# A change to a kernel

A Trainium2 kernel in raw Bass. Each change is traced through the code before it is run; then its result is given, and at the end why.

## The inputs

From the reference program:

~~~python
kernel_name = 'mk_flamingo_gated_d2_seqx_r8_19c38b'
~~~

The reference program's inputs, by name, type and shape:

~~~text
x: float32 [8, 128, 512]
ctx_4096: float32 [8, 128, 512]
mask_1x1xSxS2_ff0: float32 [1, 1, 128, 128]
g_xattn: float32 [2]
g_ffn: float32 [2]
L0_xattn_q_proj_w: float32 [4096, 512]
L0_xattn_k_proj_w: float32 [1024, 512]
L0_xattn_v_proj_w: float32 [1024, 512]
L0_xattn_o_proj_w: float32 [512, 4096]
L0_xattn_q_norm_w: float32 [128]
L0_xattn_k_norm_w: float32 [128]
L0_ffn_up: float32 [16, 32, 128]
L0_ffn_down: float32 [16, 128, 32]
L0_ffn_perm: int32 [512]
L1_xattn_Wt: float32 [128, 128]
L1_xattn_Wp: float32 [128, 128]
L1_xattn_Wg: float32 [128, 128]
L1_xattn_Wz: float32 [128, 16]
L1_xattn_gn_w: float32 [128]
L1_xattn_gn_b: float32 [128]
L1_ffn_gate_w: float32 [8, 512]
L1_ffn_gate_b: float32 [8]
L1_ffn_expert_w: float32 [8, 512, 512]
L1_ffn_expert_b: float32 [8, 512]
~~~

## The kernel

This version passes the check below. Parts that the changes do not touch are left out, as marked.

~~~python
from contextlib import ExitStack
import concourse.bass as bass
from concourse.bass import IndirectOffsetOnAxis
from concourse import mybir
F32 = mybir.dt.float32
F32R = mybir.dt.float32r
I32 = mybir.dt.int32
ALU = mybir.AluOpType
ACT = mybir.ActivationFunctionType
LN_EXP_SET = "natural_log_exp_and_others"
AX_X = mybir.AxisListType.X
P = 128
B = 8
HB = B // 2
D = 512
KT = D // P
# ... lines 17 to 20 left out
E = 8
# ... lines 22 to 32 left out
SLOTS = 6
# ... lines 34 to 36 left out
QTOK = 2 * P
HALVES = ((0, HB), (HB, B))
THIRDS = ((0, HB), (HB, HB + 2), (HB + 2, B))
# ... lines 40 to 46 left out
def newton_rsqrt(eng, sem, count, half, seed, tmp, out, three_halves):
# ... lines 48 to 51 left out
    eng.tensor_tensor(tmp, three_halves[:, 0:tmp.shape[1]], tmp, ALU.subtract).then_inc(sem, 1)
# ... lines 53 to 58 left out
def updates_with_stats(dve, s, update, updated, bn_done, mv_done, xval_done, groups):
    for lo, hi in groups:
        for i in range(lo, hi + 2):
            if i < hi:
                update(i).then_inc(updated, 1)
            if lo + 1 <= i <= hi:
                dve.wait_ge(updated, i)
                dve.bn_stats(s.bn[:, i - 1, :], s.x[:, i - 1, :]).then_inc(bn_done, 1)
            if i >= lo + 2:
                dve.wait_ge(bn_done, i - 1)
                dve.bn_aggr(s.mv[:, i - 2, :], s.bn[:, i - 2, :]).then_inc(mv_done, 1)
        layernorm_var(dve, s, mv_done, hi, slice(lo, hi)).then_inc(xval_done, 1)
# ... lines 71 to 73 left out
def layernorm_var(dve, s, step, count, cols):
    dve.wait_ge(step, count)
    return dve.tensor_scalar(s.xval[:, cols], s.mv[:, cols, 1], EPS, 0.5, ALU.add, ALU.mult)
# ... lines 77 to 81 left out
    def sem(self, name):
        self.sems.append(self.nc.alloc_semaphore(name))
        return self.sems[-1]
# ... lines 85 to 87 left out
def project_kv(nc, d, s):
    with ExitStack() as ctx:
# ... lines 90 to 135 left out
        kv_ps = s.ps[0:3]
        kT_ps = s.ps[3:5]
        xT_ps = s.ps[5:7]
# ... lines 139 to 144 left out
        def _(sp):
# ... lines 146 to 149 left out
            for dst, src in ((s.ident[:, :], d.ident), (qw[:, :], d.qw), (kw[:, :], d.kw),
# ... lines 151 to 154 left out
            for dst, src in ((s.up[:, :, :], d.up), (s.down[:, :], d.down), (s.perm_col[:, :], d.perm_col),
                             (s.wt[:, :], d.wt), (s.wzT[:, :], d.wzT), (s.wgT[:, :], d.wgT), (s.wpT[:, :], d.wpT),
                             (s.group_mean[:, :], d.group_mean), (s.gn_w[:, :], d.gn_w), (s.gn_b[:, :], d.gn_b)):
# ... lines 158 to 227 left out
        def _(pool):
            pool.memset(s.c15[:, :], 1.5).then_inc(s.c15_set, 1)
            pool.wait_ge(s.c15_set, 1)
            for i in range(NK):
                pool.wait_ge(sumsq_done, i + 1)
                reached(pool, rstd_done, i)
                pool.tensor_scalar(val[:, i % 2, :], ss[:, i % 2, :], 0.5 / P, 0.5 * EPS, ALU.mult, ALU.add)\
# ... lines 235 to 244 left out
        def _(dve):
            dve.memset(s.eps[:, :], EPS).then_inc(s.eps_set, 1)
            def split_w(w, kts):
                for kt in kts:
# ... lines 249 to 256 left out
                    dve.tensor_tensor(w_lo[:, w % 2, kt, :], w_raw[:, w % 2, kt, :],
                                      w_hi[:, w % 2, kt, :].bitcast(F32), ALU.subtract).then_inc(w_lo_done, 1)
            for kt in range(KT):
                split_w(0, [kt])
                dve.wait_ge(ctx_hi_done, kt + 1)
                dve.tensor_tensor(ctx_lo[:, kt, 0:HALF], ctx_raw[:, kt, 0:HALF], ctx_hi[:, kt, 0:HALF].bitcast(F32),
                                  ALU.subtract).then_inc(ctx_lo_done, 1)
            dve.wait_ge(small_ld, 16 * 5)
            dve.tensor_tensor(qkw[:, :], qw[:, :], kw[:, :], ALU.mult).then_inc(qkw_done, 1)
            for kt in range(KT):
                dve.wait_ge(ctx_hi_done, KT + kt + 1)
                dve.tensor_tensor(ctx_lo[:, kt, HALF:T], ctx_raw[:, kt, HALF:T], ctx_hi[:, kt, HALF:T].bitcast(F32),
                                  ALU.subtract).then_inc(ctx_lo_done, 1)
            dve.wait_ge(qkw_done, 1)
            for i in range(NU):
# ... lines 272 to 294 left out
                if i == HB + B:
                    dve.wait_ge(stats_step, 2 * B)
                    dve.tensor_scalar(xval[:, :], mv[:, :, 1], EPS, 0.5, ALU.add, ALU.mult).then_inc(xval_done, 1)
                if XT0 - 1 <= i < XT0 - 1 + B:
# ... lines 299 to 301 left out
                    dve.tensor_scalar(xln[:, n % 2, :], s.x[:, n, :], mv[:, n, 0:1], xrstd[:, n:n + 1],
                                      ALU.subtract, ALU.mult).then_inc(xln_done, 1)
                if XT0 <= i < XT0 + B:
                    n = i - XT0
                    dve.wait_ge(xT_hi_done, n + 1)
                    dve.tensor_tensor(s.xT_lo[:, :, n * P:(n + 1) * P], blocks(xT_ps[n % 2][:, :]),
                                      s.xT_hi[:, :, n * P:(n + 1) * P].bitcast(F32), ALU.subtract)\
                        .then_inc(xT_lo_done, 1)
        @block.tensor
        def _(pe):
            for i in range(NU):
# ... lines 313 to 318 left out
                tok = slice(b * P, (b + 1) * P)
                for kt in range(KT):
# ... lines 321 to 324 left out
                    hi, lo = w_hi[:, w % 2, kt, :], w_lo[:, w % 2, kt, :]
                    pe.matmul(kv_ps[i % 3][:, :], ctx_hi[:, kt, tok], hi, start=(kt == 0), stop=False)
                    pe.matmul(kv_ps[i % 3][:, :], ctx_lo[:, kt, tok], hi, start=False, stop=False)
                    last = pe.matmul(kv_ps[i % 3][:, :], ctx_hi[:, kt, tok], lo, start=False, stop=(kt == KT - 1))
                last.then_inc(kv_done, 1)
                if 2 <= i < NK + 2:
# ... lines 331 to 335 left out
                    for h in range(HG):
                        last = pe.transpose(kT_ps[n % 2][:, h * P:(h + 1) * P], k_sb[:, n % 2, h * P:(h + 1) * P],
                                            s.ident[:, :])
                    last.then_inc(kT_done, 1)
                if XT0 <= i < XT0 + B:
# ... lines 341 to 343 left out
                    for kt in range(KT):
                        last = pe.transpose(xT_ps[n % 2][:, kt * P:(kt + 1) * P], xln[:, n % 2, kt * P:(kt + 1) * P],
                                            s.ident[:, :])
# ... lines 347 to 349 left out
def attention(nc, d, s, block):
    with ExitStack() as ctx:
# ... lines 352 to 404 left out
        xT_ps, z_ps = [s.ps[i] for i in (0, 1, 4, 5)], [s.ps[i] for i in (0, 3, 0, 1)]
        def after(u, b, g, last):
            return isinstance(g, int) and g == G - 1 and b == last
        q_ps, o_ps = s.ps[0:2], s.ps[2:4]
        ss_ps, s_ps, pT_ps, oT_ps = s.ps[4], s.ps[5], s.ps[6], s.ps[7]
# ... lines 410 to 430 left out
        LN2_LAST = {HB - 1: slice(0, HB), HB + 1: slice(HB, HB + 2), B - 1: slice(HB + 2, B)}
        C45 = LN2_LAST[HB + 1]
        def unit_of(b):
            return b // HB, b % HB, slice(b // HB * HALF, (b // HB + 1) * HALF)
        @block.sync
        def _(sp):
# ... lines 437 to 469 left out
            for dst, src in ((s.gate_w[:, :, :], d.gate_w), (s.gate_b[:, :], d.gate_b), (s.eid[:, :], d.eid),
# ... lines 471 to 481 left out
        def _(act):
# ... lines 483 to 563 left out
            def copy_z(*bs):
                for n in bs:
# ... lines 566 to 579 left out
        def _(pool):
            def v_split(u, b, g, odd):
                pool.wait_ge(v_hi_done, u + 1)
                pool.tensor_tensor(v_lo[:, b % 4, :], v_raw[:, b, :], v_hi[:, b % 4, :].bitcast(F32), ALU.subtract)\
# ... lines 584 to 588 left out
            def wq_split(kt):
                def stage(u, b, g, odd):
# ... lines 591 to 593 left out
                    pool.tensor_tensor(wq_lo[odd][:, kt, :], wq_raw[:, kt, :], wq_hi[odd][:, kt, :].bitcast(F32),
                                       ALU.subtract).then_inc(wq_lo_done, 1)
                return stage
            def wo_split(h):
                def stage(u, b, g, odd):
# ... lines 599 to 601 left out
                    pool.tensor_tensor(wo_lo[odd][:, h, :], wo_raw[:, h, :], wo_hi[odd][:, h, :].bitcast(F32),
                                       ALU.subtract).then_inc(wo_lo_done, 1)
# ... lines 604 to 614 left out
            def normalise_x(n):
                pool.tensor_scalar(xln2[:, n, :], s.x[:, n, :], mv[:, n, 0:1], s.xrstd[:, n:n + 1],
                                   ALU.subtract, ALU.mult).then_inc(xln_done[0], 1)
# ... lines 618 to 638 left out
        def _(dve):
            dve.memset(qeps[:, :], P * EPS).then_inc(qeps_set, 1)
            dve.memset(s.ones[:, :], 1.0).then_inc(s.ones_set, 1)
# ... lines 642 to 644 left out
            dve.tensor_copy(s.ones_r[:, :], s.ones[:, :]).then_inc(s.ones_set, 1)
            for k in range(EXTRA):
                dve.memset(s.steps[:, k:k + 1], float(P * (k + 1))).then_inc(s.ones_set, 1)
            dve.tensor_reduce(same[:, :], s.ident[:, :].rearrange("p (q t) -> p t q", t=ROWS), axis=AX_X, op=ALU.add)\
# ... lines 649 to 652 left out
            def oT_split(u, b, g, odd):
                dve.wait_ge(oT_hi_done, u + 1)
                dve.tensor_tensor(oT_lo[:, :], oT_ps[:, :], oT_hi[:, :].bitcast(F32), ALU.subtract)\
                    .then_inc(oT_lo_done, 1)
            def mask_max(u, b, g, odd):
# ... lines 658 to 662 left out
                for h in range(HG):
                    cols = slice(h * P, (h + 1) * P)
                    last = dve.scalar_tensor_tensor(out=p_sb[:, b % 2, cols], in0=s_ps[:, cols],
                                                    scalar=rstd[:, c, h * HB + bb:h * HB + bb + 1], in1=mask[:, :],
                                                    op0=ALU.mult, op1=ALU.add)
# ... lines 668 to 671 left out
            def pick_sums(u, b, g, odd):
# ... lines 673 to 682 left out
                dve.tensor_reduce(ss[:, c, :], picked[:, :, :], axis=AX_X, op=ALU.add).then_inc(sumsq_done, 1)
            def q_half(u, b, g, odd):
# ... lines 685 to 689 left out
                dve.tensor_scalar(val[:, c, :], ss[:, c, :], 0.5, 0.5 * P * EPS, ALU.mult, ALU.add).then_inc(half_done, 1)
# ... lines 691 to 694 left out
            def pT_split(u, b, g, odd):
                dve.wait_ge(pT_hi_done, u + 1)
                dve.tensor_tensor(pT_lo[:, :], pT_ps[:, :], pT_hi[:, :].bitcast(F32), ALU.subtract)\
                    .then_inc(pT_lo_done, 1)
            def accumulate(u, b, g, odd):
                dve.wait_ge(o_done, u + 1)
                reached(dve, acc_done, u)
                dve.scalar_tensor_tensor(out=s.x[:, b, :], in0=o_ps[b % 2][:, :], scalar=s.tgates[:, 0:1],
                                         in1=s.x[:, b, :], op0=ALU.mult, op1=ALU.add).then_inc(acc_done, 1)
# ... lines 704 to 709 left out
            def split_bias(u, b, g, odd):
                if isinstance(g, int) and g == 0 and b == B - 1:
                    dve.wait_ge(s.exp_b_split, 1)
                    dve.tensor_tensor(s.exp_b_lo[:, :], s.exp_b[:, :], s.exp_b_hi[:, :].bitcast(F32), ALU.subtract)\
# ... lines 714 to 720 left out
            def normalise_ln2(u, b, g, odd):
                if after(u, b, g, HB - 1):
# ... lines 723 to 725 left out
                    for n in (2, 3):
                        dve.tensor_scalar(xln2[:, n, :], s.x[:, n, :], mv[:, n, 0:1], s.xrstd[:, n:n + 1],
                                          ALU.subtract, ALU.mult).then_inc(xln_done[1], 1)
            def normalise_ln2_45(u, b, g, odd):
                if after(u, b, g, HB + 1):
                    dve.wait_ge(xrstd_done, 2)
                    for n in (HB, HB + 1):
                        dve.tensor_scalar(xln2[:, n, :], s.x[:, n, :], mv[:, n, 0:1], s.xrstd[:, n:n + 1],
                                          ALU.subtract, ALU.mult).then_inc(xln_done[1], 1)
# ... lines 735 to 743 left out
        def _(pe):
# ... lines 745 to 754 left out
            def q_proj(u, b, g, odd):
# ... lines 756 to 758 left out
                head = slice(h * P, (h + 1) * P)
                for kt in range(KT):
                    if b == 0 and not (isinstance(g, int) and g == 0):
                        pe.wait_ge(wq_lo_done, 4 * g - 3 + kt)
                    hi, lo = wq_hi[odd][:, kt, head], wq_lo[odd][:, kt, head]
                    xh, xl = s.xT_hi[:, kt, toks], s.xT_lo[:, kt, toks]
                    pe.matmul(q_ps[b % 2][:, :], hi, xh, start=(kt == 0), stop=False)
                    pe.matmul(q_ps[b % 2][:, :], hi, xl, start=False, stop=False)
                    last = pe.matmul(q_ps[b % 2][:, :], lo, xh, start=False, stop=(kt == KT - 1))
                last.then_inc(q_done, 1)
            def sum_squares(u, b, g, odd):
# ... lines 770 to 775 left out
                for q in range(P // ROWS):
                    last = pe.matmul(ss_ps[q * ROWS:(q + 1) * ROWS, :], s.ones[:, 0:ROWS], heads[:, :, :, q, :],
                                     start=True, stop=True)
                last.then_inc(ss_done, 1)
            def p_transpose(u, b, g, odd):
                pe.wait_ge(p_done, u + 1)
                reached(pe, pT_lo_done, u)
                for h in range(HG):
                    last = pe.transpose(pT_ps[:, h * P:(h + 1) * P], p_sb[:, b % 2, h * P:(h + 1) * P],
                                        s.ident[:, :])
# ... lines 786 to 808 left out
            def transpose_x(u, b, g, odd):
                if after(u, b, g, HB - 1):
# ... lines 811 to 815 left out
                    for n in range(HB):
                        pe.wait_ge(xln_done[n // 2], n % 2 + 1)
                        for kt in range(KT):
                            last = pe.transpose(xT_ps[n][:, kt * P:(kt + 1) * P], xln2[:, n, kt * P:(kt + 1) * P],
                                                s.ident[:, :])
                        last.then_inc(xT_done, 1)
            def transpose_x45(u, b, g, odd):
                if after(u, b, g, HB + 1):
                    pe.wait_ge(xT_copied[1], 3)
                    pe.wait_ge(xT_copied[0], 1)
                    for n in (HB, HB + 1):
                        pe.wait_ge(xln_done[1], n - 1)
                        for kt in range(KT):
                            last = pe.transpose(xT_ps[n - 2][:, kt * P:(kt + 1) * P], xln2[:, n, kt * P:(kt + 1) * P],
                                                s.ident[:, :])
# ... lines 831 to 852 left out
                [(scores, 0), (sum_squares, 4), (z01, 0), (p_transpose, -1), (z2, -1), (transpose_x45, -4), (o_proj, -2),
                 (transpose_x, -4), (values, -1), (z3, -1)])
def middle(nc, d, s, block):
    with ExitStack() as ctx:
        m = Mem(nc, ctx)
        mv, xval, xseed, xtmp, xrstd = s.mv, s.xval, s.xseed, s.xtmp, s.xrstd
        xshift = m.sb("xshift3", [P, B])
        hid, xln2 = s.hid, s.hid
        xT, yU, xg, yT = s.xT2, s.yU, s.xg, s.yT
        mT = s.mT
        zbn = m.sb("zbn", [P, B, 6])
        xln3, negm, yvar, yu = (m.sb(n, [P, B]) for n in ("xln3_ln", "neg_mean3", "yvar", "yu"))
        dev = m.sb("dev", [P, B])
        ctx_res, xln, prod = s.ctx_res, s.xln3, s.prod
        row, att, yval = m.sb("att_row", [P, B]), m.sb("att", [P, B]), m.sb("yval", [P, B])
        yln, yseed, ytmp, yrstd = (m.sb(n, [P, B]) for n in ("yln", "yseed", "ytmp", "yrstd"))
        xval_done, xln_ln, xseed_done = s.xval2_done, s.xln2_ln, s.xseed2_done
        newton, xrstd_done = s.xnewton2, s.xrstd2_done
        xln_done, xT_done, xT_copied = s.xln2_done, s.xT2_done, s.xT2_copied
        ctx_nat_ld = s.ctx_nat_ld
        xT_stored = [m.sem(f"xT2_stored{c}") for c in range(3)]
        gathered = [m.sem(f"xg_gathered{n}") for n in range(3 * KT)]
# ... lines 875 to 881 stand in the diff
        dev_step, gvar_done, gvar_copied = m.sem("dev_step"), m.sem("gvar_done"), m.sem("gvar_copied")
        col_step = m.sem("col_step")
        y_done, x_done, xval3_done = m.sem("y_done"), m.sem("x2_done"), m.sem("xval3_done")
        bn_done, mv_done = m.sem("bn3_done"), m.sem("mv3_done")
        xln3_ln, xseed3_done, xrstd3_done = m.sem("xln3_ln"), m.sem("xseed3_done"), m.sem("xrstd3_done")
        newton4, negm_done = m.sem("newton_y"), m.sem("neg_mean3_done")
        newton3, xshift3_done, xln3_done = m.sem("newton3"), m.sem("xshift3_done"), m.sem("xln3_done")
        p_done, row_done, att_done = m.sem("pp_done"), m.sem("row_done"), m.sem("att_done")
        att_step, yval_done = m.sem("att_step"), m.sem("yval_done")
        yln_done, yseed_done, yrstd_done = m.sem("yln_done"), m.sem("yseed_done"), m.sem("yrstd_done")
        res_done, ctx_scaled, centred = m.sem("res_done"), m.sem("ctx_scaled"), m.sem("centred")
        s.res_done, s.centred, s.row_done, s.p_done, s.att_done = res_done, centred, row_done, p_done, att_done
        s.g_copied3, s.yrstd_done, s.xln3_done = g_copied, yrstd_done, xln3_done
        xT_ps, z_ps = {6: s.ps[0], 7: s.ps[1]}, {4: s.ps[6], 5: s.ps[7], 6: s.ps[2], 7: s.ps[3]}
        up_ps = [s.pairs[i] for i in (3, 2, 1)]
        yT_ps, g_ps = s.ps[0:2], s.ps[6:8]
        y_ps, p_ps, sm_ps = [s.ps[i] for i in (0, 2, 3)], [s.ps[i] for i in (4, 5, 0, 2)], s.ps[1]
# ... lines 899 to 904 stand in the diff
            q, jt = divmod(k - KT, KT)
            return jt, slice(HALF + q * QTOK, HALF + (q + 1) * QTOK)
        def hidden(k, j):
            if k < KT:
                return hid[:, 4 * (k % 2) + 2 * j:4 * (k % 2) + 2 * j + 2, :]
            return hid[:, 2 * (k % 4):2 * (k % 4) + 2, :].rearrange("p a (c n) -> p (a c) n", n=QTOK)[:, 2 * j:2 * j + 2, :]
        def hidden_free(k):
            return 0 if k < 2 else k - 1 if k < KT else (k - KT) // 2 + 3 if k < 2 * KT else k - 3
        @block.sync
        def _(sp):
            for pair in range(HB):
                c = (0, 0, 1, 2)[pair]
                by_act, by_dve = ((2, 0), (3, 1), (4, 2), (0, 4))[pair]
                reached(sp, xT_copied[1], by_act)
                reached(sp, xT_copied[0], by_dve)
                lo = THIRDS[c][0] * P
# ... lines 921 to 930 stand in the diff
            for e in (4, 5, 0, 1, 2, 3):
                sp.dma_start(s.exp_w[:, e, :, :], d.exp_w[e]).then_inc(s.exp_ld[e // 2], 16)
        @block.scalar
        def _(act):
            def copy_z(b):
                act.wait_ge(z_done, b + 1)
                act.activation(s.z[:, b, :], z_ps[b][:, :], ACT.Copy).then_inc(z_copied[1], 1)
            copy_z(4)
            copy_z(5)
            act.wait_ge(xval_done, 3)
            act.activation(xtmp[:, C67], xval[:, C67], ACT.Ln, scale=2.0).then_inc(xln_ln, 1)
            act.wait_ge(xln_ln, 3)
            act.activation(xseed[:, C67], xtmp[:, C67], ACT.Exp, scale=-0.5).then_inc(xseed_done, 1)
            copy_z(6)
            def copy_g(b):
                act.wait_ge(g_done, b + 1)
                act.activation(s.g[:, b, :], g_ps[b % 2][:, :], ACT.Copy).then_inc(g_copied, 1)
            def seed3(c):
                cols = slice(*THIRDS[c])
                act.wait_ge(mv_done, THIRDS[c][1])
                reached(act, xrstd3_done, c)
# ... lines 952 to 960 stand in the diff
            act.preload_act_table(ACT.Gelu)
            for k in range(PACKS):
                toks = pack(k)[1]
                if k < 2:
                    act.wait_ge(xT_done, HB + 2 + 2 * k)
                reached(act, down_done, hidden_free(k))
                for j in range(2):
                    act.wait_ge(up_done, 4 * k + 2 * j + 2)
                    act.activation(hidden(k, j), up_ps[(2 * k + j) % 3][:, :, 0:toks.stop - toks.start], ACT.Gelu)\
                        .then_inc(gelu_done, 1)
            act.preload_act_table_set(LN_EXP_SET)
            def centre(*bs):
# ... lines 973 to 992 stand in the diff
            act.activation(yseed[:, :], yln[:, :], ACT.Exp, scale=-0.5).then_inc(yseed_done, 1)
        @block.gpsimd
        def _(pool):
            def scale_ctx(bs):
                for b in bs:
                    pool.tensor_scalar(ctx_res[:, b, :], s.ctx_nat[:, b, :], s.tgates[:, 1:2], s.tb[:, 0:1],
                                       ALU.mult, ALU.add).then_inc(ctx_scaled, 1)
            def scatter(c, jt):
                lo, hi = THIRDS[c]
                pool.wait_ge(yT_copied, c * KT + jt + 1)
                pool.indirect_dma_start(out=d.yT_scr[c],
                                        out_offset=IndirectOffsetOnAxis(ap=s.perm_col[:, jt:jt + 1], axis=0),
                                        in_=yT[:, jt, lo * P:hi * P], in_offset=None).then_inc(scattered[c], 16)
            def rstd3(c):
                cols = slice(*THIRDS[c])
                pool.wait_ge(xseed3_done, c + 1)
                pool.wait_ge(xval3_done, c + 1)
                newton_rsqrt(pool, newton3, 3 * c, xval[:, cols], xseed[:, cols], xtmp[:, cols], xrstd[:, cols],
                             s.c15).then_inc(xrstd3_done, 1)
                pool.wait_ge(xrstd3_done, c + 1)
                pool.wait_ge(negm_done, c + 1)
                pool.tensor_tensor(xshift[:, cols], negm[:, cols], xrstd[:, cols], ALU.mult).then_inc(xshift3_done, 1)
            def add_ctx(*bs):
                for b in bs:
                    pool.wait_ge(ctx_scaled, b + 1)
                    pool.wait_ge(x_done, b + 1)
                    pool.tensor_tensor(ctx_res[:, b, :], s.x[:, b, :], ctx_res[:, b, :], ALU.add).then_inc(res_done, 1)
            def gather(c):
                lo, hi = THIRDS[c]
                pool.wait_ge(xT_stored[c], 16 * (hi - lo) // 2)
                for jt in range(KT):
                    pool.indirect_dma_start(out=xg[:, jt, lo * P:hi * P], out_offset=None, in_=d.xT_scr[c],
# ... lines 1025 to 1029 left out
            pool.wait_ge(col_step, 2)
# ... lines 1031 to 1050 left out
        def _(dve):
# ... lines 1052 to 1054 left out
            def normalise2(b):
                dve.tensor_scalar(xln2[:, b, :], s.x[:, b, :], mv[:, b, 0:1], xrstd[:, b:b + 1],
                                  ALU.subtract, ALU.mult).then_inc(xln_done[1], 1)
# ... lines 1058 to 1060 left out
            def z_stats(b):
# ... lines 1062 to 1064 left out
                dve.bn_aggr(s.zmv[:, b, :], zbn[:, b, :]).then_inc(zmv_done, 1)
            dve.tensor_tensor(s.tw[:, :], s.gn_w[:, :], s.tgates[:, 1:2], ALU.mult).then_inc(col_step, 1)
            dve.tensor_tensor(s.tb[:, :], s.gn_b[:, :], s.tgates[:, 1:2], ALU.mult).then_inc(col_step, 1)
# ... lines 1068 to 1072 left out
            normalise2(7)
            copy_z(7)
            copy_xT(6)
            copy_xT(7)
            z_stats(0)
            for k in range(PACKS):
                jt, toks = pack(k)
                dve.wait_ge(down_done, k + 1)
                dve.tensor_copy(yT[:, jt, toks], yT_ps[k % 2][:, 0:toks.stop - toks.start]).then_inc(yT_copied, 1)
                if k < B - 1:
                    z_stats(k + 1)
            def update_x(b):
                dve.wait_ge(y_done, b + 1)
                return dve.scalar_tensor_tensor(out=s.x[:, b, :], in0=y_ps[b % 3][:, :], scalar=s.tgates[:, 2:3],
                                                in1=s.x[:, b, :], op0=ALU.mult, op1=ALU.add)
            def negate_mean(c):
                cols = slice(*THIRDS[c])
                dve.tensor_scalar(negm[:, cols], mv[:, cols, 0], -1.0, None, ALU.mult).then_inc(negm_done, 1)
            def product(b):
                dve.wait_ge(p_done, b + 1)
                reached(dve, row_done, b - 1)
                dve.wait_ge(g_copied, b + 1)
# ... lines 1095 to 1123 stand in the diff
                product(b)
            dve.wait_ge(att_done, 1)
            dve.wait_ge(gvar_copied, 1)
            dve.tensor_tensor(yu[:, :], att_ps[:, 0:B], s.gvar[:, :], ALU.mult).then_inc(att_step, 1)
            dve.wait_ge(att_step, 1)
            dve.tensor_tensor(yvar[:, :], att_ps[:, 0:B], yu[:, :], ALU.mult).then_inc(att_step, 1)
            dve.tensor_scalar(att[:, :], att_ps[:, 0:B], 16.0, s.tw[:, 0:1], ALU.mult, ALU.mult).then_inc(att_step, 1)
            dve.wait_ge(att_step, 2)
            dve.tensor_scalar(yval[:, :], yvar[:, :], EPS, 0.5, ALU.add, ALU.mult).then_inc(yval_done, 1)
            dve.wait_ge(yseed_done, 1)
            dve.wait_ge(yval_done, 1)
            newton_rsqrt(dve, newton4, 0, yval[:, :], yseed[:, :], ytmp[:, :], yrstd[:, :], s.c15).then_inc(yrstd_done, 1)
            dve.wait_ge(yrstd_done, 1)
            dve.wait_ge(att_step, 3)
            dve.tensor_tensor(s.a_col[:, :], att[:, :], yrstd[:, :], ALU.mult).then_inc(s.a_done, 1)
        @block.tensor
        def _(pe):
            def z_product(b):
                pe.matmul(z_ps[b][:, :], mT[:, :], s.ctx_nat[:, b, :], start=True, stop=True).then_inc(z_done, 1)
            def g_product(b):
# ... lines 1144 to 1150 stand in the diff
                                        yU[:, kt, b * P:(b + 1) * P], s.ident[:, :])
                last.then_inc(y_done, 1)
            def p_product(b):
                pe.wait_ge(xln3_done, b + 1)
                if b in (2, 3):
                    pe.wait_ge(x_done, b + 5)
                reached(pe, row_done, b - 3)
                pe.matmul(p_ps[b % 4][:, :], s.wpT[:, :], xln[:, b % HB, :], start=True, stop=True)\
                    .then_inc(p_done, 1)
            pe.wait_ge(s.pT_lo_done, UNITS)
            z_product(4)
            pe.wait_ge(s.oT_lo_done, UNITS)
            z_product(5)
            pe.wait_ge(s.acc_done, UNITS)
            z_product(6)
            z_product(7)
            def transpose_x(b):
                pe.wait_ge(xln_done[1], b - 1)
                pe.wait_ge(s.z_copied[1], b - 3)
                for kt in range(KT):
                    last = pe.transpose(xT_ps[b][:, kt * P:(kt + 1) * P], xln2[:, b, kt * P:(kt + 1) * P], s.ident[:, :])
                last.then_inc(xT_done, 1)
            def up(k):
                jt, toks = pack(k)
                pe.wait_ge(gathered[jt if k < KT else k], 16)
                for i in range(HG):
# ... lines 1177 to 1186 left out
                    rows = slice(FD * i, FD * (i + 1))
                    pe.matmul(up_ps[(2 * k + i // 2) % 3][:, i % 2, 0:toks.stop - toks.start], s.up[rows, jt, :],
                              xg[rows, jt, toks], start=True, stop=True).then_inc(up_done, 1)
            def down(k):
                jt, toks = pack(k)
                pe.wait_ge(gelu_done, 2 * (k + 1))
                reached(pe, yT_copied, k - 1)
                if k < 2:
                    pe.wait_ge(xT_copied[0], k + 3)
                for i in range(HG):
                    hh = HG * jt + i
                    last = pe.matmul(yT_ps[k % 2][FD * i:FD * (i + 1), 0:toks.stop - toks.start],
                                     s.down[:, hh * FD:(hh + 1) * FD], hidden(k, i // 2)[:, i % 2, :],
                                     start=True, stop=True)
                last.then_inc(down_done, 1)
            up(0)
            transpose_x(6)
            transpose_x(7)
            for k in range(1, PACKS):
                up(k)
                down(k - 1)
            down(PACKS - 1)
# ... lines 1209 to 1234 stand in the diff
                p_product(b)
            pe.wait_ge(row_done, B)
            pe.matmul(att_ps[:, 0:B], s.group_mean[:, :], row[:, :], start=True, stop=True).then_inc(att_done, 1)
def experts(nc, d, s, block):
    with ExitStack() as ctx:
        m = Mem(nc, ctx)
        mv, xval, xrow = s.mv, s.xval, s.xrow
        xseed, xtmp, xln4 = m.sb("xseed4", [P, B]), m.sb("xtmp4", [P, B]), m.sb("xln4_ln", [P, B])
        logit, top = m.sb("logit", [P, B, E]), m.sb("top", [P, B])
        cand, first = m.sb("cand", [P, B, E]), m.sb("first", [P, B])
        hot, hot_sum = m.sb("hot", [P, B, E]), m.sb("hot_sum", [P, 2, E])
        place, pos = m.sb("place", [P, B, E]), m.sb("pos", [P, B])
        pos_i = m.sb("pos_i", [P, B], I32)
        fuller, tiles = m.sb("fuller", [P, E, EXTRA]), m.sb("tiles", [P, E])
        below, end = m.sb("below", [P, E, E]), m.sb("end", [P, E])
        past, begin = m.sb("past", [P, EXTRA, E]), m.sb("begin", [P, EXTRA])
        tile_e, tile_row = m.sb("tile_e", [P, EXTRA]), m.sb("tile_row", [P, EXTRA])
        tile_i, row_i = m.sb("tile_i", [P, EXTRA], I32), m.sb("row_i", [P, EXTRA], I32)
        x3T, gateT = s.x3T, m.sb("gateT", [P, 2, HALF])
        xs, xn, xsT_hi, xsT_lo = s.xs, s.xn, s.xsT_hi, s.xsT_lo
        x3_done, bn_done, mv_done = m.sem("x3_done"), m.sem("bn4_done"), m.sem("mv4_done")
        gateT_done, gateT_copied = m.sem("gateT_done"), m.sem("gateT_copied")
# ... lines 1257 to 1263 left out
        scattered, xs_ld = m.sem("scattered"), [m.sem(f"xs_ld{i}") for i in range(SLOTS)]
# ... lines 1265 to 1270 left out
        x3T_ps, logit_ps = [s.ps[i] for i in (2, 3, 4, 5)], (s.ps[1], s.ps[0])
        gateT_ps = rank_ps = s.ps[6:8]
        xsT_ps, y_ps = [s.ps[i] for i in (4, 5)], [s.ps[i] for i in (0, 2, 3)]
        count_ps = s.ps[1]
        warm_ps = s.ps[6]
# ... lines 1276 to 1284 left out
        def _(sp):
# ... lines 1286 to 1288 left out
            sp.wait_ge(scattered, 16 * B)
# ... lines 1290 to 1304 left out
        def _(act):
            def seed(c):
                cols = slice(c * HB, (c + 1) * HB)
                act.wait_ge(mv_done, HB * (c + 1))
# ... lines 1309 to 1353 left out
        def _(pool):
            def rstd(c):
                cols = slice(c * HB, (c + 1) * HB)
# ... lines 1357 to 1360 left out
            def scatter(c):
                pool.wait_ge(xshift_done, c + 1)
                pool.wait_ge(pos_done, c + 1)
                for b in range(c * HB, (c + 1) * HB):
                    pool.indirect_dma_start(out=d.sorted_rows, out_offset=IndirectOffsetOnAxis(ap=pos_i[:, b:b + 1], axis=0),
                                            in_=xrow[:, b, :], in_offset=None).then_inc(scattered, 16)
# ... lines 1367 to 1381 left out
        def _(dve):
            over = lambda ap, n=HB: ap.unsqueeze(1).to_broadcast([P, n, E])
            def update(b):
                dve.wait_ge(s.res_done, b + 1)
                dve.scalar_tensor_tensor(out=xrow[:, b, 0:D], in0=s.z[:, b, :], scalar=s.a_col[:, b:b + 1],
                                         in1=s.ctx_res[:, b, :], op0=ALU.mult, op1=ALU.add).then_inc(x3_done, 1)
            def stats(b):
                dve.wait_ge(x3_done, b + 1)
                dve.bn_stats(s.bn[:, b, :], xrow[:, b, 0:D]).then_inc(bn_done, 1)
            def aggregate(b):
                dve.wait_ge(bn_done, b + 1)
                dve.bn_aggr(mv[:, b, :], s.bn[:, b, :]).then_inc(mv_done, 1)
            def shift(c):
                dve.wait_ge(xrstd_done, c + 1)
                cols = slice(c * HB, (c + 1) * HB)
                dve.scalar_tensor_tensor(out=xrow[:, cols, SHIFT], in0=mv[:, cols, 0], scalar=-1.0, in1=xrow[:, cols, RSTD],
                                         op0=ALU.mult, op1=ALU.mult).then_inc(xshift_done, 1)
            def choose(c):
                cols, n = slice(c * HB, (c + 1) * HB), 5 * c
# ... lines 1401 to 1405 left out
                dve.tensor_tensor(logit[:, cols, :], logit[:, cols, :], over(s.gate_b[:, :]), ALU.add).then_inc(gate_step, 1)
# ... lines 1407 to 1412 left out
                dve.scalar_tensor_tensor(out=cand[:, cols, :], in0=cand[:, cols, :], scalar=float(E),
                                         in1=over(s.eid[:, :]), op0=ALU.mult, op1=ALU.add).then_inc(gate_step, 1)
# ... lines 1415 to 1420 left out
                dve.tensor_reduce(hot_sum[:, c, :], hot[:, cols, :].rearrange("p b e -> p e b"), axis=AX_X, op=ALU.add)\
                    .then_inc(hot_summed, 1)
            def position(c):
                cols = slice(c * HB, (c + 1) * HB)
                dve.wait_ge(rank_done, c + 1)
                dve.tensor_tensor(place[:, cols, :], rank_ps[c][:, 0:HB * E].rearrange("p (b e) -> p b e", b=HB),
                                  over(s.base[:, :]), ALU.add).then_inc(place_step, 1)
# ... lines 1428 to 1430 left out
                dve.tensor_reduce(pos[:, cols], place[:, cols, :], axis=AX_X, op=ALU.add).then_inc(pos_summed, 1)
                dve.wait_ge(pos_summed, c + 1)
                dve.tensor_copy(pos_i[:, cols], pos[:, cols]).then_inc(pos_done, 1)
            def half_var(c):
                dve.wait_ge(mv_done, HB * (c + 1))
                dve.tensor_scalar(xval[:, c * HB:(c + 1) * HB], mv[:, c * HB:(c + 1) * HB, 1], EPS, 0.5, ALU.add, ALU.mult)\
                    .then_inc(xval_done, 1)
            def list_tiles():
# ... lines 1439 to 1442 left out
                dve.tensor_reduce(tiles[:, :], fuller[:, :, :], axis=AX_X, op=ALU.add).then_inc(list_step, 1)
# ... lines 1444 to 1447 left out
                dve.tensor_reduce(end[:, :], below[:, :, :], axis=AX_X, op=ALU.add).then_inc(list_step, 1)
# ... lines 1449 to 1452 left out
                dve.tensor_reduce(tile_e[:, :], past[:, :, 0:E - 1], axis=AX_X, op=ALU.add).then_inc(list_step, 1)
# ... lines 1454 to 1456 left out
                dve.tensor_reduce(begin[:, :], past[:, :, 0:E - 1], axis=AX_X, op=ALU.add).then_inc(list_step, 1)
                dve.tensor_copy(tile_i[:, :], tile_e[:, :]).then_inc(tile_done, 1)
                dve.scalar_tensor_tensor(out=tile_row[:, :], in0=tile_e[:, :], scalar=float(T), in1=s.extra_row[:, :],
                                         op0=ALU.mult, op1=ALU.add).then_inc(list_step, 1)
                dve.wait_ge(list_step, 9)
                dve.scalar_tensor_tensor(out=tile_row[:, :], in0=begin[:, :], scalar=-float(P), in1=tile_row[:, :],
                                         op0=ALU.mult, op1=ALU.add).then_inc(list_step, 1)
                dve.wait_ge(list_step, 10)
                dve.tensor_copy(row_i[:, :], tile_row[:, :]).then_inc(tile_done, 1)
            def split_w(n):
                e = ORDER[n]
                for kt in range(KT):
                    dve.wait_ge(w_hi_done, KT * n + kt + 1)
                    dve.tensor_tensor(s.ew_lo[:, e, kt, :], s.exp_w[:, e, kt, :], s.ew_hi[:, e, kt, :].bitcast(F32),
                                      ALU.subtract).then_inc(w_lo_done, 1)
# ... lines 1472 to 1511 left out
            def split_x(t):
                dve.wait_ge(xsT_hi_done, t + 1)
                dve.tensor_tensor(xsT_lo[:, t % 2, :], xsT_ps[t % 2][:, :], xsT_hi[:, t % 2, :].bitcast(F32),
                                  ALU.subtract).then_inc(xsT_lo_done, 1)
            def add_y(t):
                slot = t % SLOTS
                dve.wait_ge(y_done, t + 1)
                dve.scalar_tensor_tensor(out=xs[:, slot, 0:D], in0=y_ps[t % 3][:, :], scalar=s.tgates[:, 3:4],
                                         in1=xs[:, slot, 0:D], op0=ALU.mult, op1=ALU.add).then_inc(res_done, 1)
# ... lines 1521 to 1525 left out
        def _(pe):
            def transpose_x3(b):
                pe.wait_ge(x3_done, b + 1)
                reached(pe, x3T_copied, b - 3)
                for kt in range(KT):
                    last = pe.transpose(x3T_ps[b % 4][:, kt * P:(kt + 1) * P], xrow[:, b, kt * P:(kt + 1) * P], s.ident[:, :])
                last.then_inc(x3T_done, 1)
                keep_warm(2)
            def keep_warm(n):
                for i in range(n):
                    pe.matmul(logit_ps[1][:, 0:P], s.ident[:, :], s.g[:, 0, 0:P], start=True, stop=True)
# ... lines 1537 to 1561 left out
            def ranks(c):
                pe.wait_ge(hot_done, c + 1)
                cols = lambda k: slice(k * E, HB * E)
                of = lambda n: hot[:, c * HB:c * HB + n, :].rearrange("p b e -> p (b e)")
                pe.matmul(rank_ps[c][:, cols(0)], s.rows_before[:, :], of(HB), start=True, stop=False)
                for k in range(1, HB):
                    last = pe.matmul(rank_ps[c][:, cols(k)], s.ones[:, :], of(HB - k), start=False, stop=(c == 0 and k == HB - 1))
                if c:
                    last = pe.matmul(rank_ps[c][:, cols(0)], s.ones[:, :], hot_sum[:, 0, :].unsqueeze(1).to_broadcast([P, HB, E]),
# ... lines 1571 to 1576 left out
            pe.matmul(count_ps[:, 0:E], s.ones[:, :], hot_sum[:, 0, :], start=True, stop=False)
            pe.matmul(count_ps[:, 0:E], s.ones[:, :], hot_sum[:, 1, :], start=False, stop=True).then_inc(count_done, 1)
# ... lines 1579 to 1585 left out
            def transpose_tile(t):
                pe.wait_ge(xn_done, t + 1)
                reached(pe, xsT_lo_done, t - 1)
                for kt in range(KT):
                    last = pe.transpose(xsT_ps[t % 2][:, kt * P:(kt + 1) * P], xn[:, t % 2, kt * P:(kt + 1) * P], s.ident[:, :])
                last.then_inc(xsT_done, 1)
            def multiply(t):
# ... lines 1593 to 1604 left out
                for kt in range(KT):
                    if t < E:
                        pe.wait_ge(w_lo_done, KT * t + kt + 1)
                    cols = slice(kt * P, (kt + 1) * P)
# ... lines 1609 to 1615 left out
def flamingo(nc, a, out):
# ... lines 1617 to 1622 left out
    d.ident, d.qw, d.kw, d.mask = a["ident"], a["q_norm"], a["k_norm"], a["mask"]
# ... lines 1624 to 1627 left out
    d.wt, d.wzT, d.wgT, d.wpT = a["wt"], a["wzT"], a["wgT"], a["wpT"]
    d.group_mean, d.gn_w, d.gn_b = a["group_mean"], a["gn_w"], a["gn_b"]
    d.gate_w, d.gate_b = a["gate_w_l"], a["gate_b"].to_broadcast([P, E])
# ... lines 1631 to 1637 left out
    d.xT_scr = [nc.dram_tensor(f"xT_scr{c}", (D, (hi - lo) * P), F32, kind="Internal").ap()
                for c, (lo, hi) in enumerate(THIRDS)]
    d.yT_scr = [nc.dram_tensor(f"yT_scr{c}", (D, (hi - lo) * P), F32, kind="Internal").ap()
                for c, (lo, hi) in enumerate(THIRDS)]
# ... lines 1642 to 1645 left out
    with ExitStack() as ctx:
# ... lines 1647 to 1649 left out
        s.ps = [s.pairs[i // 2][:, i % 2, :] for i in range(8)]
# ... lines 1651 to 1659 left out
        s.xT2 = s.yU = s.at("xT2", [P, KT, T], 112)
# ... lines 1661 to 1664 left out
        s.ident = m.sb("ident_sb", [P, P])
# ... lines 1666 to 1670 left out
        s.wt, s.wzT, s.wgT, s.mT = (m.sb(n, [P, P]) for n in ("wt", "wzT", "wgT", "mT"))
        s.wpT, s.group_mean, s.perm_col = m.sb("wpT", [P, P]), m.sb("group_mean", [P, P]), m.sb("perm_col", [P, KT], I32)
        s.up, s.down = m.sb("up", [P, KT, P]), m.sb("down", [P, D])
        s.gn_w, s.gn_b, s.tw, s.tb = (m.sb(n, [P, 1]) for n in ("gn_w", "gn_b", "tw", "tb"))
        s.zmv, s.gmean, s.gvar = m.sb("zmv", [P, B, 2]), m.sb("gmean", [P, B]), m.sb("gvar", [P, B])
        s.nmean, s.a_col = m.sb("nmean", [P, B]), m.sb("a_col", [P, B])
        s.gate_w, s.gate_c, s.gate_b = m.sb("gate_w", [P, KT, E]), m.sb("gate_c", [P, KT, P // KT]), m.sb("gate_b", [P, E])
# ... lines 1678 to 1681 left out
        s.ones, s.steps, s.fold = m.sb("ones", [P, P]), m.sb("steps", [P, EXTRA]), m.sb("fold", [P, E])
# ... lines 1683 to 1687 left out
        s.filled, s.ones_set, s.exp_b_ld = m.sem("filled"), m.sem("ones_set"), m.sem("exp_b_ld")
# ... lines 1689 to 1714 left out
def kernel(**inputs):
# ... lines 1716 to 1723 left out
    arrays = {
# ... lines 1725 to 1741 left out
        "wgT": i["L1_xattn_Wg"].T,
# ... lines 1743 to 1749 left out
        "ident": np.eye(P, dtype=np.float32),
# ... lines 1751 to 1756 left out
        "rows_before": np.triu(np.ones((P, P), np.float32), 1),
        "upto": np.tril(np.ones((E, E), np.float32)).reshape(1, E, E),
        "group_mean": np.kron(np.eye(8), np.full((16, 16), 1 / 16)).astype(np.float32),
# ... lines 1760 to 1768 left out
~~~

## The check

Each version is built for the chip and then run in the instruction-level simulator with its race detector on. The run must end, and the outputs must be finite and agree with the reference within bounds. A version can fail by a data race, a semaphore race, a deadlock, NaN or inf, wrong values, a read of memory that it has not written, or a refusal by the build. The simulator fills memory that was never written with NaN and refuses most reads of bytes that still belong to an earlier tile.

## Change 1, to the kernel above

~~~diff
--- before.py
+++ after.py
@@ -875,7 +875,7 @@
         up_done, gelu_done, down_done = m.sem("up_done"), m.sem("gelu_done"), m.sem("down_done")
         yT_copied = m.sem("yT_copied")
         scattered = [m.sem(f"yT_scattered{c}") for c in range(3)]
-        yU_ld = [m.sem(f"yU_ld{i}") for i in range(3)]
+        yU_ld = [m.sem(f"yU_ld{i}") for i in range(B // 2)]
         z_done, z_copied = s.z_done, s.z_copied
         g_done, g_copied = m.sem("g_done"), m.sem("g_copied")
         zbn_done, zmv_done, gmean_done = m.sem("zbn_done"), m.sem("zmv_done"), m.sem("gmean_done")
@@ -899,6 +899,7 @@
         att_ps = s.ps[6]
         PACKS = 3 * KT
         C67 = slice(HB + 2, B)
+        WARM = 12
         def pack(k):
             if k < KT:
                 return k, slice(0, HALF)
@@ -921,10 +922,14 @@
                 tok = slice(pair * QTOK, (pair + 1) * QTOK)
                 sp.dma_start(d.xT_scr[c][:, tok.start - lo:tok.stop - lo].rearrange("(k p) n -> p k n", p=P),
                              xT[:, :, tok]).then_inc(xT_stored[c], 16)
-            for c, (lo, hi) in enumerate(THIRDS):
-                sp.wait_ge(scattered[c], 16 * KT)
-                sp.dma_start(yU[:, :, lo * P:hi * P], d.yT_scr[c].rearrange("(k p) n -> p k n", p=P))\
-                    .then_inc(yU_ld[c], 16)
+            for i in range(B // 2):
+                c = max(i - 1, 0)
+                if i != 1:
+                    sp.wait_ge(scattered[c], 16 * KT)
+                lo = THIRDS[c][0] * P
+                tok = slice(i * QTOK, (i + 1) * QTOK)
+                sp.dma_start(yU[:, :, tok], d.yT_scr[c][:, tok.start - lo:tok.stop - lo].rearrange("(k p) n -> p k n", p=P))\
+                    .then_inc(yU_ld[i], 16)
             for e in (6, 7):
                 sp.dma_start(s.exp_w[:, e, :, :], d.exp_w[e]).then_inc(s.exp_ld[e // 2], 16)
             sp.wait_ge(y_done, B)
@@ -952,9 +957,9 @@
                 act.activation(xln3[:, cols], mv[:, cols, 1], ACT.Ln, bias=s.eps[:, 0:1]).then_inc(xln3_ln, 1)
                 act.wait_ge(xln3_ln, c + 1)
                 act.activation(xseed[:, cols], xln3[:, cols], ACT.Exp, scale=-0.5).then_inc(xseed3_done, 1)
-            def normalise3(c):
-                act.wait_ge(xshift3_done, c + 1)
-                for b in range(*THIRDS[c]):
+            def normalise3(*bs):
+                for b in bs:
+                    act.wait_ge(xshift3_done, 1 if b < HB else b // 2)
                     reached(act, p_done, b - HB + 1)
                     act.activation(xln[:, b % HB, :], s.x[:, b, :], ACT.Identity, bias=xshift[:, b:b + 1],
                                    scale=xrstd[:, b:b + 1]).then_inc(xln3_done, 1)
@@ -973,20 +978,24 @@
                 act.wait_ge(col_step, 3)
                 for b in bs:
                     act.activation(s.z[:, b, :], s.z[:, b, :], ACT.Identity, bias=s.nmean[:, b:b + 1]).then_inc(centred, 1)
-            for b in range(5):
-                copy_g(b)
+            copy_g(0)
+            copy_g(1)
+            centre(0, 1)
+            copy_g(2)
+            centre(2, 3, 4, 5)
+            copy_g(3)
+            copy_g(4)
             seed3(0)
             copy_g(5)
+            normalise3(0, 1)
+            seed3(1)
+            normalise3(2, 3)
             copy_g(6)
-            normalise3(0)
-            seed3(1)
-            centre(0, 1)
-            normalise3(1)
+            seed3(2)
+            normalise3(4)
             copy_g(7)
-            seed3(2)
-            centre(2)
-            normalise3(2)
-            centre(3, 4, 5, 6, 7)
+            normalise3(5, 6, 7)
+            centre(6, 7)
             act.wait_ge(att_step, 2)
             act.activation(yln[:, :], yvar[:, :], ACT.Ln, bias=s.eps[:, 0:1]).then_inc(yln_done, 1)
             act.wait_ge(yln_done, 1)
@@ -1095,29 +1104,25 @@
                 dve.tensor_tensor_reduce(out=prod[:, b % 2, :], in0=p_ps[b % 4][:, :], in1=s.g[:, b, :],
                                          scale=1.0, scalar=0.0, op0=ALU.mult, op1=ALU.add,
                                          accum_out=row[:, b:b + 1]).then_inc(row_done, 1)
-            updates_with_stats(dve, s, update_x, x_done, bn_done, mv_done, xval3_done, THIRDS[:1])
-            negate_mean(0)
             dve.wait_ge(gmean_done, 1)
+            dve.tensor_copy(s.gmean[:, :], sm_ps[:, 0:B]).then_inc(dev_step, 1)
+            dve.wait_ge(zmv_done, B)
+            dve.wait_ge(dev_step, 1)
+            dve.tensor_scalar(s.nmean[:, :], s.gmean[:, :], -1.0, None, ALU.mult).then_inc(col_step, 1)
+            dve.tensor_tensor(dev[:, :], s.zmv[:, :, 0], s.gmean[:, :], ALU.subtract).then_inc(dev_step, 1)
+            dve.wait_ge(dev_step, 2)
+            dve.tensor_tensor(dev[:, :], dev[:, :], dev[:, :], ALU.mult).then_inc(dev_step, 1)
+            dve.wait_ge(dev_step, 3)
+            dve.tensor_tensor(dev[:, :], dev[:, :], s.zmv[:, :, 1], ALU.add).then_inc(dev_step, 1)
             dve.wait_ge(s.gate_ld, 16 * GATE_LOADS)
             dve.wait_ge(s.ones_set, 4 + EXTRA)
             dve.scalar_tensor_tensor(out=s.gate_c[:, :, 0:E], in0=sm_ps[:, 320:320 + E].unsqueeze(1).to_broadcast([P, KT, E]),
                                      scalar=-1.0 / D, in1=s.gate_w[:, :, :], op0=ALU.mult, op1=ALU.add)\
                 .then_inc(s.gate_centred, 1)
-            dve.tensor_copy(s.gmean[:, :], sm_ps[:, 0:B]).then_inc(dev_step, 1)
-            dve.wait_ge(zmv_done, B)
-            dve.wait_ge(dev_step, 1)
-            dve.tensor_tensor(dev[:, :], s.zmv[:, :, 0], s.gmean[:, :], ALU.subtract).then_inc(dev_step, 1)
-            dve.tensor_scalar(s.nmean[:, :], s.gmean[:, :], -1.0, None, ALU.mult).then_inc(col_step, 1)
-            dve.wait_ge(dev_step, 2)
-            dve.tensor_tensor(dev[:, :], dev[:, :], dev[:, :], ALU.mult).then_inc(dev_step, 1)
-            dve.wait_ge(dev_step, 3)
-            dve.tensor_tensor(dev[:, :], dev[:, :], s.zmv[:, :, 1], ALU.add).then_inc(dev_step, 1)
-            updates_with_stats(dve, s, update_x, x_done, bn_done, mv_done, xval3_done, THIRDS[1:2])
-            negate_mean(1)
-            product(0)
-            updates_with_stats(dve, s, update_x, x_done, bn_done, mv_done, xval3_done, THIRDS[2:3])
-            negate_mean(2)
-            for b in range(1, B):
+            for c in range(3):
+                updates_with_stats(dve, s, update_x, x_done, bn_done, mv_done, xval3_done, THIRDS[c:c + 1])
+                negate_mean(c)
+            for b in range(B):
                 if b == B - 2:
                     dve.wait_ge(gvar_done, 1)
                     dve.tensor_scalar(s.gvar[:, :], sm_ps[:, 256:256 + B], 256.0, None, ALU.mult).then_inc(gvar_copied, 1)
@@ -1144,7 +1149,7 @@
                 reached(pe, g_copied, b - 1)
                 pe.matmul(g_ps[b % 2][:, :], s.wgT[:, :], s.ctx_nat[:, b, :], start=True, stop=True).then_inc(g_done, 1)
             def transpose_y(b):
-                pe.wait_ge(yU_ld[0 if b < HB else b // 2 - 1], 16)
+                pe.wait_ge(yU_ld[b // 2], 16)
                 reached(pe, x_done, b - 2)
                 for kt in range(KT):
                     last = pe.transpose(y_ps[b % 3][:, kt * P:(kt + 1) * P],
@@ -1209,26 +1214,29 @@
             for b in range(2):
                 g_product(b)
             pe.wait_ge(yT_copied, PACKS)
-            for b in range(HB):
-                transpose_y(b)
             pe.wait_ge(zmv_done, B)
             pe.wait_ge(s.gate_ld, 16 * GATE_LOADS)
             pe.wait_ge(s.ones_set, 4)
             for kt in range(KT):
                 pe.matmul(sm_ps[:, 320:320 + E], s.ones[:, :], s.gate_w[:, kt, 0:E], start=(kt == 0), stop=(kt == KT - 1))
             pe.matmul(sm_ps[:, 0:B], s.group_mean[:, :], s.zmv[:, :, 0], start=True, stop=True).then_inc(gmean_done, 1)
-            for b in range(2, 6):
-                g_product(b)
+            g_product(2)
+            for i in range(WARM):
+                pe.matmul(s.ps[4][:, 0:P], s.ident[:, :], s.wgT[:, :], start=True, stop=True)
+            for b in range(HB):
+                transpose_y(b)
+            g_product(3)
             transpose_y(4)
             transpose_y(5)
+            g_product(4)
+            g_product(5)
+            transpose_y(6)
+            transpose_y(7)
             g_product(6)
             p_product(0)
-            transpose_y(6)
-            transpose_y(7)
             g_product(7)
-            p_product(1)
-            p_product(2)
-            p_product(3)
+            for b in range(1, HB):
+                p_product(b)
             pe.wait_ge(dev_step, 4)
             pe.matmul(sm_ps[:, 256:256 + B], s.group_mean[:, :], dev[:, :], start=True, stop=True).then_inc(gvar_done, 1)
             for b in range(HB, B):
~~~

### Trace

1. The hunks in order.
- H1: `yU_ld` goes from 3 to 4 semaphores.
- H2: `WARM = 12` is added.
- H3: SP loads `yU` in four 256-column pieces instead of three thirds.
- H4: `normalise3` takes single batches, with its own wait per batch.
- H5: the ACT order of `copy_g`, `seed3`, `normalise3` and `centre` changes.
- H6: on DVE the gmean/nmean/dev chain moves ahead of all updates. `gate_c` now follows dev_step 4. `product(0)` moves behind the updates.
- H7: `transpose_y` waits on `yU_ld[b // 2]`.
- H8: on PE the sm_ps matmuls precede the y transposes. Twelve matmuls into bank 4 are added, and the g and p products are reordered.

2. H3, indices. i=0: c=0, waits scattered[0]≥64, lo=0, scratch columns 0:256. i=1: c=0, no new wait, 256:512 of a scratch 512 wide. i=2: c=1, lo=512, tok 512:768, so 0:256 of 256. i=3: c=2, lo=768, 0:256. Is the missing wait at i=1 a hole? SP met scattered[0]≥64 at i=0 earlier in its own stream, so all four scatters have landed in full.

3. H3, overwrite. `s.xT2 = s.yU`, so a load overwrites columns that the xT stores read. The columns of i=0 and i=1 were read by stores counted in xT_stored[0]. `gather(0)` waits 16·2, and the c=0 scatter data descends from that gather. Thirds 1 and 2 each have one store, and their load waits for scattered[1] or scattered[2]. The same chain holds piece by piece.

4. H7. b=0,1 wait yU_ld[0]; b=2,3 wait [1]; b=4,5 wait [2]; b=6,7 wait [3]. Each semaphore receives exactly one load of 16, so no wait can be met by a different DMA. The Trainium skill's DMA page warns about loads in flight sharing a semaphore; here each has its own. One extra semaphore is used; the total is not printed in full, so it cannot be summed against the 256 on the core, of which some are reserved.

5. H8, bank 4. Who last used `s.ps[4]`? `up_ps[1]` is pair 2, banks 4 and 5, last read by Gelu. `down(PACKS - 1)` waits gelu_done≥24, which is every Gelu. The warm matmuls come later on PE. The next user is `p_product(0)`, also on PE with start=True, and its only reader waits p_done. PE matmuls complete in program order. `s.ident` and `s.wgT` are already read by earlier transposes and g products, are SBUF operands, and give a legal [128,128] output.

6. H8, banks 0–3. `y_ps` is banks 0,2,3. yT_copied≥12 frees 0 and 1, and the Gelus free 2 and 3. sm_ps is bank 1, written after the same yT_copied wait. `transpose_y(3)` reuses bank 0 under x_done≥1, `transpose_y(6)` under x_done≥4, `transpose_y(7)` reuses bank 2 under x_done≥5. All are correct for b−3. p_ps[2] is bank 0, guarded by x_done≥7 (update 6 done); p_ps[3] is bank 2, guarded by x_done≥8.

7. H6, bank 1. DVE reads `sm_ps[:, 320:320 + E]` for gate_c, formerly before the dev chain. Now the read follows the dev_step increment to 4, while PE does `pe.wait_ge(dev_step, 4)` and writes sm_ps 256:264 in the same bank. Distinct columns still collide, by the skill's PSUM page. dev_step alone therefore no longer orders the two. What stands before the gvar matmul on PE? p_product(2) and p_product(3), with `pe.wait_ge(x_done, b + 5)`, that is 7 and 8. Those increments come from update_x, queued on DVE behind gate_c. ScalarE/VectorE/GpSimdE queues are strict FIFO. This case needs only that gate_c has finished reading. x_done≥8 is eight updates later, with stats and semaphore waits between; mv_done and xln3_done chains follow as well. The bank read is over before the gvar write.

8. H6, data. gmean copy gives dev_step 1. nmean and the first dev op both wait for 1. The square waits for 2 and the add for 3. nmean raises col_step to 3, after tw and tb. `dve.wait_ge(zmv_done, B)` precedes nmean, so z_stats has finished with s.z when `centre` overwrites it in place under col_step≥3.
Each batch is centred once: 0,1 then 2–5 then 6,7.

9. H4, waits. b=0..3: xshift3_done≥1. b=4,5: 2. b=6,7: 3. These match THIRDS. The slot guard p_done≥b−3 is unchanged, giving 1,2,3,4 for b=4..7. The order of b stays 0..7, so xln3_done≥b+1 still means batch b.

10. Deadlock on the early part. ACT: g0, g1, centre(0,1). That needs col_step 3, hence gmean_done, which PE raises before g_product(2) and which needs only DVE and loads. PE g2 needs g_copied≥1, given. ACT g2 and centre(2..5) run. PE y0–y3: y3 needs x_done≥1, and DVE reaches its updates after gate_c, which waits on loads and its own memsets. PE g3 needs g_copied≥2. y4, y5 need x_done 2 and 3. g4 and g5 need g_copied 3 and 4. ACT copies g3 and g4, seed3(0) needs mv_done≥4, g5.

11. The later part. PE y6, y7 need x_done 4 and 5: available, as y_done is already 6. g6 needs g_copied≥5. p0 needs xln3_done≥1: ACT's normalise3(0,1) stands after g5 and needs xshift3_done 1, from pool after negate_mean(0). seed3(1) needs mv_done≥6 and xrstd3_done 1. ACT g6 follows PE g6, already issued before p0. normalise3(4) needs p_done≥1. PE g7 needs g_copied≥6, ACT g7 follows. p1 needs xln3_done≥2; p2 and p3 need x_done 7 and 8, which DVE provides without any product. normalise3(5,6,7) need p_done 2,3,4, all before gvar. p4 needs row_done≥1: DVE product(0) needs p_done 1, g_copied 1. At b=6 DVE waits gvar_done, issued on PE before p4. No cycle. The pool call order is left out, but its printed helpers wait only on counters shown to advance here.

12. Was any overwrite ordered by the old order? y_done≥8 releases exp_w loads, now ahead of g6 and p0. g7 and p1 already came after y7 before. Printed placements do not show an overlap. normalise3(0,1) still follows g5, y5 and thus scattered[1], as before. att_ps is bank 6: row_done≥8 implies g_copied≥8. `product(0)` later keeps its row_done chain and prod slots.

13. Weighing. The riskiest access is the gate_c read of bank 1 after dev_step 4, closed by `pe.wait_ge(x_done, b + 5)` in p_product(3) ahead of the gvar matmul. The cross-engine order of products and copies has no cycle, and the four load pieces cover all columns with right waits. The residual doubt lies in unprinted placements and the pool order. A pass is forecast.

Verdict before the run: it passes the check (chance of passing: 88 in 100).

### Result

The version passed the check. It also gave the right result on a Trainium2 chip.

## Why change 1 passed

A near version failed with a data race:

~~~text
PsumBankConflict: PSUM bank conflict (core 0): DVE READ(banks0) and the earlier PE WRITE(banks0) both use PSUM bank 1, partitions 0-31, and nothing orders them: the earlier instruction is PE instruction #2928 and engine DVE is only synchronized with PE instructions through #2924.
Prior Instruction I-7816 :  PE Matmult out=[dt.float32@banks0_set+832:[[1024, 128], [1, 8]]] in=[dt.float32@gate_w_set+24:[[32, 128], [1, 8]], dt.float32@ones_set:[[128, 128], [1, 128]]] start_tensor_calc=False stop_tensor_calc=True tile_size=(128, 128) tile_position=(0, 0)  update:S[gsum_done]++1
[cut]
~~~

From that version to this one:

~~~diff
--- before.py
+++ after.py
@@ -880,5 +880,4 @@
         g_done, g_copied = m.sem("g_done"), m.sem("g_copied")
         zbn_done, zmv_done, gmean_done = m.sem("zbn_done"), m.sem("zmv_done"), m.sem("gmean_done")
-        gsum_done = m.sem("gsum_done")
         dev_step, gvar_done, gvar_copied = m.sem("dev_step"), m.sem("gvar_done"), m.sem("gvar_copied")
         col_step = m.sem("col_step")
@@ -1116,5 +1115,4 @@
             dve.wait_ge(dev_step, 3)
             dve.tensor_tensor(dev[:, :], dev[:, :], s.zmv[:, :, 1], ALU.add).then_inc(dev_step, 1)
-            dve.wait_ge(gsum_done, 1)
             dve.wait_ge(s.gate_ld, 16 * GATE_LOADS)
             dve.wait_ge(s.ones_set, 4 + EXTRA)
@@ -1220,11 +1218,10 @@
             pe.wait_ge(s.gate_ld, 16 * GATE_LOADS)
             pe.wait_ge(s.ones_set, 4)
+            for kt in range(KT):
+                pe.matmul(sm_ps[:, 320:320 + E], s.ones[:, :], s.gate_w[:, kt, 0:E], start=(kt == 0), stop=(kt == KT - 1))
             pe.matmul(sm_ps[:, 0:B], s.group_mean[:, :], s.zmv[:, :, 0], start=True, stop=True).then_inc(gmean_done, 1)
-            for kt in range(KT):
-                last = pe.matmul(sm_ps[:, 320:320 + E], s.ones[:, :], s.gate_w[:, kt, 0:E], start=(kt == 0), stop=(kt == KT - 1))
-            last.then_inc(gsum_done, 1)
             g_product(2)
             for i in range(WARM):
-                pe.matmul(s.ps[4][:, 0:P], s.ident[:, :], s.z[:, 0, 0:P], start=True, stop=True)
+                pe.matmul(s.ps[4][:, 0:P], s.ident[:, :], s.wgT[:, :], start=True, stop=True)
             for b in range(HB):
                 transpose_y(b)
~~~

The fragile place is bank 1, `sm_ps`. It holds both the gate sums (columns from 320) and the group means (columns from 0). In this version the `KT` matmuls into `sm_ps[:, 320:320 + E]` come first. The `s.group_mean` matmul that carries `.then_inc(gmean_done, 1)` comes last. PE matmuls complete in program order (TensorE skill page), so `dve.wait_ge(gmean_done, 1)` covers all five writes before the copy of `sm_ps[:, 0:B]` and the later `gate_c` read.

The near version signalled `gmean_done` first, then wrote the gate sums. DVE waited on `gsum_done` only after the dev chain. The message fits: DVE was synchronized through #2924, likely the mean matmul, and the conflicting write is #2928, four matmuls later, at `banks0_set+832`, which is 512 + 320. The read is likely the `s.gmean` copy; the message does not name it. Its columns differ, but the skill's PSUM page guards by bank and quadrant.

The return path holds too: the gvar matmul follows `pe.wait_ge(x_done, b + 5)`, and those updates sit behind the `gate_c` read on DVE.

The near version also fed the warm matmuls `s.z[:, 0, 0:P]`, which `centre(0, 1)` rewrites in place; a likely second race, not run on its own.

The trace in hindsight. The forecast was right. Steps 7 and 10 came nearest. Step 7 closes the later hazard in bank 1, the `gate_c` read against the gvar matmul. Step 10 notes that `gmean_done` is raised before `g_product(2)`. Neither tests the earlier hazard that the near version hit: the `s.gmean` copy against the gate-sum matmuls, closed by their place ahead of the mean matmul. Step 13 therefore names a different access as the riskiest. The pass settles in the simulator the doubts left in steps 11 and 12 about the Pool call order and unseen placements; both rested on left-out lines. The chip run gave the right result as well.

To carry over. When a DVE read of a PSUM bank is moved, or PE writes to that bank are reordered, check that the wait before the read covers the last PE write into the bank before the read, even where the columns differ. Then check that the next PE write to the bank waits for the read.
